# A change to a kernel

A Trainium2 kernel in raw Bass. Each change is traced through the code before it is run; then its result is given, and at the end why.

## The inputs

From the reference program:

~~~python
kernel_name = 'mk_seq_preln_d1_jaxref_r4_13ca23'
~~~

The reference program's inputs, by name, type and shape:

~~~text
L0_attn_x: float32 [8, 512, 256]
L0_attn_wq: float32 [256, 256]
L0_attn_wk: float32 [256, 256]
L0_attn_wv: float32 [256, 256]
L0_attn_wo: float32 [256, 256]
L0_attn_wg1: float32 [256, 128]
L0_attn_wg2: float32 [128, 256]
L0_attn_norm_w: float32 [256]
L0_ffn_centroids: float32 [8, 256]
L0_ffn_ln_g: float32 [8, 256]
L0_ffn_ln_b: float32 [8, 256]
L0_ffn_w1: float32 [8, 1024, 256]
L0_ffn_b1: float32 [8, 1024]
L0_ffn_w2: float32 [8, 256, 1024]
L0_ffn_b2: float32 [8, 256]
~~~

## The kernel

This version passes the check below. Parts that the changes do not touch are left out, as marked.

~~~python
from contextlib import ExitStack
from collections import namedtuple
import numpy as np
import concourse.bass as bass
from concourse import mybir
ALU = mybir.AluOpType
ACT = mybir.ActivationFunctionType
F32 = mybir.dt.float32
BF16 = mybir.dt.bfloat16
F32R = mybir.dt.float32r
I32 = mybir.dt.int32
U8 = mybir.dt.uint8
AX_X = mybir.AxisListType.X
P = 128
EPS = 1e-5
Step = namedtuple("Step", "half par of")
def before(s, n):
    v = s.par - n
    return Step(s.half + v // s.of, v % s.of, s.of)
def number(s):
    return s.half * s.of + s.par
def need(eng, sem, per, s, k):
    base = per * s.par + k + 1
    if not isinstance(s.half, int):
        eng.wait_ge(sem, s.half * (s.of * per) + base)
    elif s.of * per * s.half + base > 1:
        eng.wait_ge(sem, s.of * per * s.half + base)
def start_at_one(eng, sems):
    for s in sems:
        eng.sem_inc(s, 1)
def build_program(nc, x, wq, wk, wv, wo, wg1, wg2, norm_w, centroids_t, ln_g, ln_b, w1_t, b1, w2_t, b2, out):
    NSEQ, T, D = x.shape
    G1 = wg1.shape[1]
    E = b2.shape[0]
    F = w1_t.shape[1] // (E * (D // P))
    TJ = T // P
    DC = D // P
    H = D // P
    NCH = H * TJ
    FC = F // P
    N = NSEQ * T
    NT = N // P
    TILES = NT + E - 1
    TS = TILES + 1
    LEVELS = 7
    HALF = P // 2
    QSCALE = (2.0 * P) ** -0.5
    RW = 2 * D + 1
    SKIP = 2 * N
    SLOTS = 4
    PAIRS = NCH // 2
    LAST = (TILES - 1) // SLOTS
    assert D == 2 * P and T == 4 * P and G1 == P and NSEQ % 2 == 0 and E == 8
    rows = nc.dram_tensor("routed_rows", (N, RW), F32, kind="Internal").ap()
    ctx = ExitStack()
    with ctx:
        def sb(name, shape, dt):
            return ctx.enter_context(nc.sbuf_tensor(name, shape, dt))
        def sem(name):
            return ctx.enter_context(nc.semaphore(name))
        w1_sb = sb("w1_sb", [P, E * DC * F], F32)
        PHASE1_AB = 24576
        ARENA = 33808
# ... lines 64 to 66 left out
            def __init__(self, at, end):
                self.at, self.end = at, end
            def take(self, n):
                self.at += n
                assert self.at <= self.end, (self.at, self.end)
                return arena[:, self.at - n:self.at]
            def take_rounded(self, name, n):
                self.take(n)
                return nc.alloc_sbuf_tensor_at(name, [P, n], F32R, offset=arena_at + 4 * (self.at - n))[:, :]
# ... lines 76 to 103 left out
        mask_f = xn2[:, 0:LEVELS * 2 * HALF]
# ... lines 105 to 115 left out
        WIDE = NT * E
# ... lines 117 to 141 left out
        masks = sb("masks", [P, LEVELS * NCH * HALF], U8)
# ... lines 143 to 148 left out
        cent_sb = sb("cent_sb", [P, DC * E], F32)
# ... lines 150 to 168 left out
        bank_a = [ctx.enter_context(nc.psum_tensor(f"bank_a{i}", [P, 512], F32)) for i in range(2)]
        bank_l = [ctx.enter_context(nc.psum_tensor(f"bank_l{i}", [P, 512], F32)) for i in range(2)]
        bank_b = [ctx.enter_context(nc.psum_tensor(f"bank_b{i}", [P, 512], F32)) for i in range(2)]
        bank_c = [ctx.enter_context(nc.psum_tensor(f"bank_c{i}", [P, 512], F32)) for i in range(2)]
# ... lines 173 to 176 left out
        s_wvg = sem("wvg_loaded")
        s_wo_in = sem("wo_loaded")
        s_small = sem("small_loaded")
# ... lines 180 to 185 left out
        s_wo = sem("wo_scaled")
# ... lines 187 to 229 left out
        s_xn2t = sem("xn2t_ready")
# ... lines 231 to 257 left out
        s_mask = sem("mask_made")
        def tiles(buf, w=D):
            return buf.rearrange("p (j d) -> p j d", d=w)
        def tree(buf, l):
            n = H * T
            at = 0 if l == 0 else 2 * n - (2 * n >> l)
            return buf[:, at:at + (n >> l)]
        def halves(ap, l):
            return ap.rearrange("p (n two h) -> p n two h", two=2, h=2 ** l)
        def factor(buf, h, l, second):
            n = P >> (l + 1)
            return strided(tree(buf, l), h * TJ * 2 * n + 1 - second, [2 * n, TJ], [2, n], [0, 2 ** l])
        def strided(base, at, *dims):
            return bass.AP(base.tensor, base.offset + at, [list(base.ap[0]), *[list(d) for d in dims]])
        K_EVEN, Q_EVEN, Q_ODD, K_ODD = 0, P, 2 * P, 3 * P
        PAIR = 4 * P
        def keys(buf, h=None):
            n = PAIRS if h is None else PAIRS // H
            return strided(buf, 0 if h is None else h * n * PAIR, [PAIR, n], [K_ODD - K_EVEN, 2], [1, P])
        def queries(buf):
            return strided(buf, Q_EVEN, [PAIR, PAIRS], [1, 2 * P])
        def chunk(buf, h, c, which):
            at = (h * TJ // 2 + c // 2) * PAIR + which[c % 2]
            return buf[:, at:at + P]
        KEY, QUERY = (K_EVEN, K_ODD), (Q_EVEN, Q_ODD)
        def level_queries(buf, m, l):
            h = 2 ** l
            return strided(buf, m * PAIR + Q_EVEN + h, [Q_ODD - Q_EVEN - h, 2], [2 * h, P // (2 * h)], [1, h])
        def updated(buf, h, l, second):
            w = 2 ** l
            return strided(buf, h * TJ * 2 * P + second * (P + w), [2 * P, TJ], [2 * w, P // (2 * w)], [1, w])
        def mixed_from(buf, h, l, odd):
            w = 2 ** l
            return strided(buf, h * TJ * 2 * P + odd * (K_ODD + w), [PAIR, PAIRS // H], [2 * w, P // (2 * w)], [1, w])
        def mixed_to(buf, h, l, odd):
            w = 2 ** l
            return strided(buf, h * (PAIRS // H) * P + odd * w, [P, PAIRS // H], [2 * w, P // (2 * w)], [1, w])
        def picked(buf, l, odd):
            h = 2 ** l
            return strided(buf, P if odd else h, [2 * P, PAIRS], [2 * h, P // (2 * h)], [1, h])
        def split_chunks(ap):
            return ap.rearrange("p (m two s) -> p m two s", two=2, s=P)
        def packed(ap, l):
            return ap.rearrange("p (n h) -> p n h", h=2 ** l)
        x_t = x.rearrange("b (j p) d -> b p j d", p=P)
        rows_t = rows.rearrange("(b j p) r -> b p j r", p=P, j=TJ)
        def seq_rows(ap, s):
            if isinstance(s.half, int):
                return ap[number(s)]
            return ap[bass.ds(number(s), 1)].squeeze(0)
        def need_apart(eng, sem, per, s, k):
            need(eng, sem, per, s, k)
            eng.sem_inc(s_held, 1)
        def column(buf, t):
            if isinstance(t.half, int):
                return buf[:, number(t):number(t) + 1]
            return buf[:, bass.ds(number(t), 1)]
        def aff_of(c):
            if isinstance(c.half, int):
                return aff[:, number(c) * TJ * E:(number(c) + 1) * TJ * E]
            return aff[:, bass.ds(number(c) * (TJ * E), TJ * E)]
        def expert_of(t):
            if isinstance(t.half, int):
                return tile_expert[0:1, number(t):number(t) + 1]
            return tile_expert[0:1, bass.ds(number(t), 1)]
        def ones_wide():
            return ones[:, 0:1].broadcast_to([P, WIDE])
        def low_w2(eng, t, n):
            e = eng.value_load(expert_of(t), min_val=0, max_val=E - 1)
            need(eng, s_ye, 1, before(t, 2), 1)
            need(eng, s_wh, 2, t, n + 1)
            w = FC * D // 2
            eng.tensor_tensor(w2_low[t.par % 2][:, n * w:(n + 1) * w], w2_sb[:, bass.ds(e * (FC * D) + n * w, w)],
                              w2_high[t.par % 2][:, n * w:(n + 1) * w], ALU.subtract).then_inc(s_wl[n], 1)
        block = ctx.enter_context(nc.Block())
        def pipeline(eng, step):
            def at(i):
                a = Step(i // 2, i % 2, 2)
                step(a if i < NSEQ else None, before(a, 1) if 0 < i <= NSEQ else None, before(a, 2) if i > 1 else None,
                     before(a, -1) if i + 1 < NSEQ else None)
            for i in range(2):
                at(i)
            with eng.Fori(1, NSEQ // 2 - 1) as half:
                for par in range(2):
                    a = Step(half, par, 2)
                    step(a, before(a, 1), before(a, 2), before(a, -1))
            for i in range(NSEQ - 2, NSEQ + 2):
                at(i)
        def rounds(eng, turn):
            for i in range(SLOTS):
                turn(Step(0, i, SLOTS))
            with eng.Fori(1, LAST - 1) as r:
                for i in range(SLOTS):
                    turn(Step(r, i, SLOTS))
            for i in range((LAST - 1) * SLOTS, TILES):
                turn(Step(i // SLOTS, i % SLOTS, SLOTS))
        def exists(t):
            return not isinstance(t.half, int) or number(t) < TILES
        @block.sync
        def _(sp):
# ... lines 358 to 362 left out
            def step(a, b, c, nxt):
                if nxt is not None and b is not None:
                    need_apart(sp, s_xn, TJ, b, TJ)
                    sp.dma_start(tiles(x_sb[nxt.par]), seq_rows(x_t, nxt)).then_inc(s_x[nxt.par], 16)
# ... lines 367 to 369 left out
                if c is not None:
# ... lines 371 to 373 left out
                    sp.dma_start(seq_rows(rows_t, c), tiles(row_sb, RW)).then_inc(s_row_out, 16)
                if a is None and b is not None:
                    need(sp, s_o, 2, b, 2)
                    need(sp, s_og, 2, b, 2)
# ... lines 378 to 380 left out
            pipeline(sp, step)
            need(sp, s_y, 2, Step(NSEQ // 2 - 1, 1, 2), 2)
            sp.wait_ge(s_row_out, 16 * NSEQ + 16)
            sp.dma_start(b2_sb, b2.rearrange("e f -> (e f)").partition_broadcast(P)).then_inc(s_b2, 16)
        @block.gpsimd
        def _(pool):
            start_at_one(pool, [*s_ve.values(), *s_rstd.values(), s_tree, s_qk, s_q0, s_base, s_take, s_put, s_wl[1]])
            made = 0
            def own(ins):
                nonlocal made
                made += 1
                ins.then_inc(s_setup, 1)
                pool.wait_ge(s_setup, made)
# ... lines 394 to 402 left out
            def make_masks():
                pool.memset(mask_f, 1.0).then_inc(s_setup, 1)
                for side in range(2):
                    pool.wait_ge(s_setup, made + 1 + side * 2 * LEVELS)
                    for l in range(LEVELS):
                        h = 2 ** l
                        for odd in range(2):
                            at = (2 * l + odd) * HALF
                            view = mask_f[:, at:at + HALF].rearrange("p (n h) -> p n h", h=h)
                            sign = -1 if side else 1
                            pool.affine_select(out=view, in_=view, compare_op=ALU.is_ge, fill=0.0,
                                               base=(1 + odd) * h - 1 if side else -odd * h,
                                               pattern=[[-sign * 2 * h, HALF // h], [0, h]],
                                               channel_multiplier=sign).then_inc(s_setup, 1)
                pool.wait_ge(s_setup, made + 1 + 4 * LEVELS)
                pool.sem_inc(s_mask, 1)
            def norm(n, s):
                need_apart(pool, s_mom[n], TJ, s, TJ)
                pool.tensor_scalar(var_eps[n][:, :], mom[n][:, :, 1], EPS, None, ALU.add).then_inc(s_ve[n], 1)
                need(pool, s_ve[n], 1, s, 1)
                pool.tensor_tensor(rstd[n][:, :], var_eps[n][:, :], minus_half[:, :], ALU.pow).then_inc(s_rstd[n], 1)
            def step(a, b, c, nxt):
# ... lines 425 to 427 left out
                if a is not None:
                    dec = decay[a.par]
                    need(pool, s_f0, H, a, H)
                    need(pool, s_state, 5, before(a, 2), 5)
                    for l in range(1, LEVELS + 1):
                        if l > 1:
                            need(pool, s_tree, LEVELS, a, l - 1)
                        two = tree(dec, l - 1).rearrange("p (n two) -> p n two", two=2)
                        pool.tensor_tensor(tree(dec, l), two[:, :, 0], two[:, :, 1], ALU.mult).then_inc(s_tree, 1)
# ... lines 437 to 450 left out
                if c is not None:
                    need(pool, s_zn, TJ, c, 0)
                    norm("z", c)
                    need(pool, s_xn2, TJ, c, TJ)
                    pool.wait_ge(s_row_out, number(c) * 16 + 16)
                    pool.tensor_tensor(tiles(row_sb, RW)[:, :, D:2 * D], tiles(x1), tiles(xn2), ALU.add).then_inc(s_base, 1)
            norm("x", Step(0, 0, 2))
            make_masks()
            pipeline(pool, step)
            pool.wait_ge(s_aff, NSEQ + 1)
            made += 1 + 4 * LEVELS
            own(pool.iota(iota_r, pattern=[[1, P]], base=0, channel_multiplier=0, allow_small_or_imprecise_dtypes=True))
            own(pool.affine_select(out=below, in_=ones[:, :], compare_op=ALU.is_gt, fill=0.0, base=0,
# ... lines 464 to 467 left out
            def gather(t):
                p = t.par
                need(pool, s_yo, 1, before(t, SLOTS), 1)
                pool.tensor_copy(take_now[:, p:p + 1], column(take_idx, t)).then_inc(s_take, 1)
                need_apart(pool, s_take, 1, t, 1)
                pool.indirect_dma_start(out=gathered[p], out_offset=None, in_=rows,
                                        in_offset=bass.IndirectOffsetOnAxis(ap=take_now[:, p:p + 1], axis=0)).then_inc(s_rows[p], 16)
            def scatter(t):
                p = t.par
                if not isinstance(t.half, int) or t.half > 0:
                    pool.wait_ge(s_out[p], t.half * 16)
                pool.tensor_copy(put_now[:, p:p + 1], column(put_idx, t)).then_inc(s_put, 1)
                need_apart(pool, s_put, 1, t, 1)
                need_apart(pool, s_yo, 1, t, 1)
                pool.indirect_dma_start(out=out, out_offset=bass.IndirectOffsetOnAxis(ap=put_now[:, p:p + 1], axis=0),
                                        in_=y_out[p], in_offset=None, bounds_check=N - 1, oob_is_err=False).then_inc(s_out[p], 16)
            for p in range(SLOTS):
                gather(Step(0, p, SLOTS))
            low_w2(pool, Step(0, 0, SLOTS), 1)
            def turn(t):
                if exists(before(t, -1)):
                    low_w2(pool, before(t, -1), 1)
                if exists(before(t, -SLOTS)):
                    gather(before(t, -SLOTS))
                scatter(t)
# ... lines 493 to 496 left out
        def _(act):
            start_at_one(act, [s_mix, s_xn, s_f, s_on, s_xnt, s_k, s_qs, s_g1, s_v, s_gate, s_kt, s_ont, s_xn2, s_xn2t, s_aff, s_alpha, s_zn, s_xl, s_now, s_wh, s_hr])
            act.dma_start(wg1_sb.rearrange("p (c n) -> p c n", c=DC), wg1.rearrange("(c p) n -> p c n", p=P)).then_inc(s_wvg, 16)
            act.dma_start(wv_sb.rearrange("p (c n) -> p c n", c=DC), wv.rearrange("(c p) n -> p c n", p=P)).then_inc(s_wvg, 16)
            act.dma_start(wg2_sb, wg2).then_inc(s_wvg, 16)
            act.dma_start(wo_sb.rearrange("p (c n) -> p c n", c=DC), wo.rearrange("(c p) n -> p c n", p=P)).then_inc(s_wo_in, 16)
            act.dma_start(norm_col[:, :], norm_w).then_inc(s_wo_in, 16)
            act.dma_start(cent_sb[:, :], centroids_t).then_inc(s_small, 16)
            act.dma_start(g_col[:, :], ln_g).then_inc(s_small, 16)
            act.dma_start(b_col[:, :], ln_b).then_inc(s_small, 16)
            act.dma_start(b1_col[:, :], b1).then_inc(s_small, 16)
            for e in range(E):
                act.dma_start(w1_sb[:, e * DC * F:(e + 1) * DC * F], w1_t[:, e * DC * F:(e + 1) * DC * F]).then_inc(s_w1, 16)
            def copy(dst, src):
                return act.activation(dst, src, ACT.Copy)
            def mix(b, l, h):
                need(act, s_lev, H * LEVELS, b, H * (l - 1) + h + 1 if l > 0 else 0)
                if l == 0:
                    need(act, s_k, H, b, h + 1)
                for odd in range(2):
                    if l > 0:
                        need(act, s_up, 2 * H * LEVELS, b, 2 * (H * (l - 1) + h) + odd + 1)
                    copy(mixed_to(k_mix[l % 2], h, l, odd), mixed_from(kq[b.par], h, l, odd)).then_inc(s_mix, 1)
            def normed(n, dst, src, s, j, done):
                act.activation(dst, tiles(src)[:, j], ACT.Identity, bias=shift[n][:, j:j + 1],
                               scale=rstd[n][:, j:j + 1]).then_inc(done, 1)
            def x_norm(a):
                need(act, s_shift["x"], 1, a, 1)
                need(act, s_tp, DC, a, 0)
                for j in range(TJ):
                    normed("x", tiles(xn)[:, j], x_sb[a.par], a, j, s_xn)
            def xn_copy(a, i):
                need(act, s_tp, DC, a, i + 1)
                if i == 0:
                    need(act, s_gz, 2, a, 0)
                copy(xn_t[:, i * T:(i + 1) * T], bank_a[i][:, :]).then_inc(s_xnt, 1)
            def k_sigmoid(a, h):
                need(act, s_kz, H, a, h + 1)
                if h == 0:
                    need(act, s_k7, 1, before(a, 2), 1)
                act.activation(keys(kq[a.par], h), split_chunks(bank_a[h][:, :]), ACT.Sigmoid).then_inc(s_k, 1)
            def one_minus_k(a, h):
                if h == 0:
                    need(act, s_up, 2 * H * LEVELS, before(a, 2), 2 * H * LEVELS)
                need(act, s_k, H, a, h + 1)
                act.activation(split_chunks(tree(decay[a.par], 0)[:, h * T:(h + 1) * T]), keys(kq[a.par], h), ACT.Copy,
                               bias=1.0, scale=-1.0).then_inc(s_f, 1)
            def q_sigmoid(a, h):
                need(act, s_qz, H, a, h + 1)
                if h == 0:
                    need(act, s_qk, 1, a, 0)
                    need(act, s_q0, 1, a, 0)
                act.activation(q_raw[:, h * T:(h + 1) * T], bank_a[h][:, :], ACT.Sigmoid).then_inc(s_qs, 1)
            def o_norm(c, j):
                need(act, s_shift["o"], 1, c, 1)
                normed("o", tiles(o_sb)[:, j], o_sb, c, j, s_on)
            def o_copy(c, i):
                need(act, s_ot, DC, c, i + 1)
                if i == 0:
                    need(act, s_y, 2, c, 0)
                copy(o_t[:, i * T:(i + 1) * T], bank_c[i][:, :]).then_inc(s_ont, 1)
            def g1_copy(a):
                need(act, s_g1z, 1, a, 1)
                copy(g1_t, bank_a[0][:, :]).then_inc(s_g1, 1)
            def k_tok_copies(b):
                need(act, s_k7, 1, b, 1)
                need(act, s_kv, 2, b, 0)
                copy(k_tok[:, 0:512], bank_b[0][:, :]).then_inc(s_kt, 1)
                copy(k_tok[:, 512:768], bank_b[1][:, 0:256]).then_inc(s_kt, 1)
            def xn2_norm(c):
                need(act, s_shift["u"], 1, c, 1)
                need(act, s_base, 1, c, 0)
                need(act, s_stat["z"], TJ, c, 0)
                need(act, s_t2, DC, c, 0)
                for j in range(TJ):
                    normed("u", tiles(xn2)[:, j], x1, c, j, s_xn2)
            def xn2_copies(c):
                need(act, s_affz, 1, c, 0)
                for i in range(DC):
                    need(act, s_t2, DC, c, i + 1)
                    copy(xn2_t[:, i * T:(i + 1) * T], bank_c[i][:, :]).then_inc(s_xn2t, 1)
            def v_copy(a, i):
                if i == 0:
                    need(act, s_o, 2, before(a, 2), 2)
                need(act, s_vz, 2, a, i + 1)
                copy(v_sb[a.par][:, i * 512:(i + 1) * 512], bank_a[1 - i][:, :]).then_inc(s_v, 1)
            def gate_sigmoid(a, i):
                if i == 0:
                    need(act, s_og, 2, before(a, 2), 2)
                need(act, s_gz, 2, a, i + 1)
                act.activation(gate[a.par][:, i * 512:(i + 1) * 512], bank_a[1 - i][:, :], ACT.Sigmoid).then_inc(s_gate, 1)
            def affinities(c):
                need(act, s_affz, 1, c, 1)
                need(act, s_best, 1, c, 1)
                copy(aff_of(c), bank_c[0][:, 0:TJ * E]).then_inc(s_aff, 1)
                act.activation(tiles(row_sb, RW)[:, :, 2 * D], aff_best[:, :], ACT.Sigmoid).then_inc(s_alpha, 1)
            def zn_norm(c):
                need(act, s_shift["z"], 1, c, 1)
                act.wait_ge(s_row_out, number(c) * 16 + 16)
                for j in range(TJ):
                    normed("z", tiles(row_sb, RW)[:, j, 0:D], xn2, c, j, s_zn)
            def step(a, b, c, nxt):
                def of(s, f, *args):
                    if s is not None:
                        f(s, *args)
# ... lines 602 to 638 left out
                of(c, affinities)
            x_norm(Step(0, 0, 2))
            pipeline(act, step)
            act.wait_ge(s_small, 64)
            act.wait_ge(s_idx, 3)
            def gains(t):
                e = act.value_load(expert_of(t), min_val=0, max_val=E - 1)
                need(act, s_zt, 1, t, 1)
                need(act, s_h, 2, before(t, 2), 2)
                for i in range(DC):
                    act.activation(xl_t[t.par % 2][:, i * P:(i + 1) * P], bank_b[0][:, i * P:(i + 1) * P], ACT.Identity,
                                   bias=b_col[:, bass.ds(e * DC + i, 1)], scale=g_col[:, bass.ds(e * DC + i, 1)]).then_inc(s_xl, 1)
            def copy_w1(t, n):
                e = act.value_load(expert_of(t), min_val=0, max_val=E - 1)
                need(act, s_h, 2, before(t, 1), n + 1)
                w = slice(n * F // 2, (n + 1) * F // 2)
                src = w1_sb[:, bass.ds(e * (DC * F), DC * F)].rearrange("p (c f) -> p c f", c=DC)
                copy(w1_now.rearrange("p (c f) -> p c f", c=DC)[:, :, w], src[:, :, w]).then_inc(s_now, 1)
            def high_w2(t, n):
                e = act.value_load(expert_of(t), min_val=0, max_val=E - 1)
                need(act, s_ye, 1, before(t, 2), 1)
                w = FC * D // 2
                copy(w2_high[t.par % 2][:, n * w:(n + 1) * w], w2_sb[:, bass.ds(e * (FC * D) + n * w, w)]).then_inc(s_wh, 1)
            def relu(t):
                need(act, s_ye, 1, t, 0)
                for i in range(2):
                    need(act, s_hb, 2, t, i + 1)
                    w = slice(i * F // 2, (i + 1) * F // 2)
                    act.activation(h_high[:, w], h_sb[:, w], ACT.Relu).then_inc(s_hr, 1)
# ... lines 668 to 682 left out
            act.wait_ge(s_row_out, 16 * NSEQ + 16)
            t0, t1 = Step(0, 0, SLOTS), Step(0, 1, SLOTS)
            for n in range(2):
                copy_w1(t0, n)
# ... lines 687 to 694 left out
        def _(pe):
            start_at_one(pe, [s_tp, s_kz, s_qz, s_g1z, s_vz, s_gz, s_dz, s_lev, s_k7, s_kv, s_o, s_ot, s_y, s_t2, s_affz, s_zt, s_h, s_ye])
            def level(b, l, h):
                buf = kq[b.par]
                if l == 0:
                    need(pe, s_q0, 1, b, 1)
                need(pe, s_mix, 2 * H * LEVELS, b, 2 * (H * l + h + 1))
                need(pe, s_pick, 2 * LEVELS, b, 2 * max(l - 1, 0))
                for m in range(h * PAIRS // H, (h + 1) * PAIRS // H):
                    bank = bank_l[l % 2][:, m * P:(m + 1) * P].rearrange("p (two n h) -> p two n h", two=2, h=2 ** l)
                    ins = pe.matmul(bank, k_mix[l % 2][:, m * P:(m + 1) * P], level_queries(buf, m, l), start=True, stop=True)
                ins.then_inc(s_lev, 1)
            def transposes(a, i):
                need(pe, s_xn, TJ, a, TJ)
                need(pe, s_at0, H, a, 0)
                for j in range(TJ):
                    m = pe.transpose(bank_a[i][:, j * P:(j + 1) * P], tiles(xn)[:, j, i * P:(i + 1) * P], ident[:, :])
                m.then_inc(s_tp, 1)
            def channels(w, width, h, bank, i):
                return pe.matmul(bank[:, :], w[:, i * width + h * P:i * width + (h + 1) * P], xn_t[:, i * T:(i + 1) * T],
                                 start=(i == 0), stop=(i == DC - 1))
            def k_proj(a, h, i):
                need(pe, s_xnt, DC, a, max(h, i) + 1)
                m = channels(wk_sb, D, h, bank_a[h], i)
                if i == DC - 1:
                    m.then_inc(s_kz, 1)
            def q_proj(a, h, i):
                need(pe, s_k, H, a, h + 1)
                m = channels(wq_sb, D, h, bank_a[h], i)
                if i == DC - 1:
                    m.then_inc(s_qz, 1)
            def g1_proj(a):
                need(pe, s_q, H, a, 1)
                for i in range(DC):
                    m = channels(wg1_sb, G1, 0, bank_a[0], i)
                m.then_inc(s_g1z, 1)
            def v_proj(a, half):
                if half == 0:
                    need(pe, s_q, H, a, 2)
                else:
                    need(pe, s_g1, 1, a, 1)
                for j in range(2):
                    for i in range(DC):
                        t0 = i * T + (2 * half + j) * P
                        m = pe.matmul(bank_a[1 - half][:, j * D:(j + 1) * D], xn_t[:, t0:t0 + P], wv_sb[:, i * D:(i + 1) * D],
                                      start=(i == 0), stop=(i == DC - 1))
                m.then_inc(s_vz, 1)
            def gate_proj(a, half):
                need(pe, s_g1, 1, a, 1)
                need(pe, s_v, 2, a, half + 1)
                for j in range(2):
                    t0 = (2 * half + j) * P
                    m = pe.matmul(bank_a[1 - half][:, j * D:(j + 1) * D], g1_t[:, t0:t0 + P], wg2_sb[:, :], start=True, stop=True)
                m.then_inc(s_gz, 1)
            def diagonal(a, h):
                need(pe, s_qk, 1, a, 1)
                need(pe, s_gate, 2, a, h + 1)
                pe.matmul(bank_a[1 - h][:, :], ones[:, :], qk[:, h * T:(h + 1) * T], start=True, stop=True).then_inc(s_dz, 1)
            def k_transposes(b):
                need(pe, s_up, 2 * H * LEVELS, b, 2 * H * LEVELS)
                need(pe, s_og, 2, b, 0)
                for c in range(TJ - 1):
                    for h in range(H):
                        n = c * H + h
                        m = pe.transpose(bank_b[n // 4][:, n % 4 * P:(n % 4 + 1) * P],
                                         chunk(kq[b.par], h, c, KEY), ident[:, :])
                m.then_inc(s_k7, 1)
            def key_values(b):
                need(pe, s_v, 2, b, 2)
                for c in range(TJ - 1):
                    for h in range(H):
                        n = c * H + h
                        if n % 4 == 0:
                            need(pe, s_kt, 2, b, n // 4 + 1)
                        if n == 4:
                            m.then_inc(s_kv, 1)
                        m = pe.matmul(bank_b[n // 4][:, n % 4 * P:(n % 4 + 1) * P], k_tok[:, n * P:(n + 1) * P],
                                      v_sb[b.par][:, n * P:(n + 1) * P], start=True, stop=True)
                m.then_inc(s_kv, 1)
            def outputs(b, half, between=None):
                need(pe, s_pick, 2 * LEVELS, b, 2 * LEVELS)
                need(pe, s_state, 5, b, 5)
                for c in (2 * half, 2 * half + 1):
# ... lines 778 to 782 left out
                            pe.matmul(dst, chunk(kq[b.par], h, c, QUERY), state[:, n * P:(n + 1) * P], start=True, stop=False)
                        m = pe.matmul(dst, attn_t[b.par][:, t0:t0 + P], v_sb[b.par][:, c * D + h * P:c * D + (h + 1) * P],
                                      start=(c == 0), stop=True)
                        if (c % 2, h) == (1, H - 1):
                            m.then_inc(s_o, 1)
                        if between is not None:
                            between(2 * (c * H + h))
                            between(2 * (c * H + h) + 1)
            def o_transposes(c, i):
                need(pe, s_on, TJ, c, TJ)
                if i == 0:
                    need(pe, s_aff, 1, c, 0)
                    need(pe, s_best, 1, c, 0)
                else:
                    need(pe, s_xn2t, DC, c, 0)
                for j in range(TJ):
                    m = pe.transpose(bank_c[i][:, j * P:(j + 1) * P], tiles(o_sb)[:, j, i * P:(i + 1) * P], ident[:, :])
                m.then_inc(s_ot, 1)
            def out_proj(c, half, j):
                need(pe, s_ont, DC, c, DC)
                for i in range(DC):
                    t0 = i * T + (2 * half + j) * P
                    m = pe.matmul(bank_c[half][:, j * D:(j + 1) * D], o_t[:, t0:t0 + P], wo_sb[:, i * D:(i + 1) * D],
                                  start=(i == 0), stop=(i == DC - 1))
                if j == 1:
                    m.then_inc(s_y, 1)
            def xn2_transposes(c):
                need(pe, s_xn2, TJ, c, TJ)
                need(pe, s_x1, 2, c, 2)
                for i in range(DC):
                    for j in range(TJ):
                        m = pe.transpose(bank_c[i][:, j * P:(j + 1) * P], tiles(xn2)[:, j, i * P:(i + 1) * P], ident[:, :])
                    m.then_inc(s_t2, 1)
            def affinity(c, n):
                j, i = n // DC, n % DC
                if n == 0:
                    need(pe, s_xn2t, DC, c, DC)
                m = pe.matmul(bank_c[0][:, j * E:(j + 1) * E], xn2_t[:, i * T + j * P:i * T + (j + 1) * P],
                              cent_sb[:, i * E:(i + 1) * E], start=(i == 0), stop=(i == DC - 1))
                if n == DC * TJ - 1:
                    m.then_inc(s_affz, 1)
            def step(a, b, c, nxt):
                def of(s, f, *args):
                    if s is not None:
                        f(s, *args)
                of(b, level, 0, 0)
                of(a, transposes, 0)
                of(a, transposes, 1)
                of(b, level, 0, 1)
                of(a, k_proj, 0, 0)
                of(b, level, 1, 0)
                of(a, k_proj, 0, 1)
                of(b, level, 1, 1)
                of(a, k_proj, 1, 0)
                of(b, level, 2, 0)
                of(a, k_proj, 1, 1)
                of(b, level, 2, 1)
                of(a, q_proj, 0, 0)
                of(b, level, 3, 0)
                of(a, q_proj, 0, 1)
                of(b, level, 3, 1)
                of(c, o_transposes, 0)
                of(c, o_transposes, 1)
                of(b, level, 4, 0)
                of(a, q_proj, 1, 0)
                of(b, level, 4, 1)
                of(c, out_proj, 0, 0)
                of(b, level, 5, 0)
                of(c, out_proj, 0, 1)
                of(b, level, 5, 1)
                of(c, out_proj, 1, 0)
                of(b, level, 6, 0)
                of(c, out_proj, 1, 1)
                of(b, level, 6, 1)
                of(a, q_proj, 1, 1)
                of(b, k_transposes)
                of(a, g1_proj)
                of(b, key_values)
                of(a, v_proj, 0)
                of(a, v_proj, 1)
                of(a, gate_proj, 0)
                if a is None:
                    of(b, outputs, 0)
                    of(b, outputs, 1)
                    of(c, xn2_transposes)
                    for n in range(DC * TJ):
                        of(c, affinity, n)
                    return
                of(c, xn2_transposes)
                of(a, gate_proj, 1)
                of(a, diagonal, 0)
                if b is not None:
                    outputs(b, 0, None if c is None else lambda n: affinity(c, n))
                of(a, diagonal, 1)
                of(b, outputs, 1)
            pe.wait_ge(s_const, 1)
            pe.wait_ge(s_wqk, 32)
            pe.wait_ge(s_wvg, 48)
            pe.wait_ge(s_wo, DC)
            pe.wait_ge(s_small, 64)
            pipeline(pe, step)
            pe.wait_ge(s_r, 5)
            pe.wait_ge(s_const, 2)
            pe.matmul(bank_a[0][:, 0:WIDE], below, onehot, start=True, stop=True)
            pe.matmul(bank_a[1][:, 0:WIDE], ones[:, :], onehot, start=True, stop=True).then_inc(s_rank, 1)
            for g in range(4):
                pe.wait_ge(s_hot, g + 4)
                for t in range(g * NT // 4, (g + 1) * NT // 4):
                    m = pe.matmul(bank_b[1][:, 0:3 * TS], lo_hot[:, t * P:(t + 1) * P], hi_hot[:, t * 3 * TS:(t + 1) * 3 * TS],
                                  start=(t == 0), stop=(t == NT - 1))
            m.then_inc(s_inv, 1)
            def z_transposes(t):
                p = t.par
                pe.wait_ge(s_rows[p], t.half * 16 + 16)
                need(pe, s_xl, DC, t, 0)
                for i in range(DC):
                    m = pe.transpose(bank_b[0][:, i * P:(i + 1) * P], gathered[p][:, i * P:(i + 1) * P], ident[:, :])
                m.then_inc(s_zt, 1)
            def up(t):
                need(pe, s_xl, DC, t, DC)
                for k in range(FC):
                    if k % 4 == 0:
                        need(pe, s_hb, 2, before(t, 1), k // 4 + 1)
                        need(pe, s_now, 2, t, k // 4 + 1)
                    for i in range(DC):
                        m = pe.matmul(bank_a[k // 4][:, k % 4 * P:(k % 4 + 1) * P], w1_now[:, i * F + k * P:i * F + (k + 1) * P],
                                      xl_t[t.par % 2][:, i * P:(i + 1) * P], start=(i == 0), stop=(i == DC - 1))
                    if k % 4 == 3:
                        m.then_inc(s_h, 1)
            def down(t):
                p = t.par % 2
                need(pe, s_yb, 1, before(t, 2), 1)
                for k in range(FC):
                    if k % 4 == 0:
                        need(pe, s_hr, 2, t, k // 4 + 1)
                        need(pe, s_hl, 2, t, k // 4 + 1)
                        need(pe, s_wh, 2, t, k // 4 + 1)
                        need(pe, s_wl[k // 4], 1, t, 1)
                    for n, (h, w) in enumerate(((h_low, w2_high), (h_high, w2_low), (h_high, w2_high))):
                        m = pe.matmul(bank_c[p][:, 0:D], h[:, k * P:(k + 1) * P], w[p][:, k * D:(k + 1) * D],
                                      start=(k == 0 and n == 0), stop=(k == FC - 1 and n == 2))
                m.then_inc(s_ye, 1)
            pe.wait_ge(s_idx, 3)
            pe.wait_ge(s_w1, 16 * E)
            z_transposes(Step(0, 0, SLOTS))
            z_transposes(Step(0, 1, SLOTS))
            up(Step(0, 0, SLOTS))
            pe.wait_ge(s_w2, 16 * E)
            def turn(t):
                if exists(before(t, -1)):
                    up(before(t, -1))
                if exists(before(t, -2)):
                    z_transposes(before(t, -2))
                down(t)
            rounds(pe, turn)
        @block.vector
        def _(dve):
            start_at_one(dve, [*s_stat.values(), *s_mom.values(), *s_shift.values(), s_f0, s_q, s_up, s_pick, s_state, s_og,
                               s_x1, s_at0, s_best, s_hb, s_wl[0], s_hl, s_yb, s_yo])
            def sums(n, src, js):
                for j in js:
                    dve.bn_stats(stat[n][:, j, :], tiles(src)[:, j]).then_inc(s_stat[n], 1)
            def moments(n, s):
                for j in range(TJ):
                    need_apart(dve, s_stat[n], TJ, s, j + 1)
                    dve.bn_aggr(mom[n][:, j, :], stat[n][:, j, :]).then_inc(s_mom[n], 1)
            def stats(n, src, s):
                sums(n, src, range(TJ))
                moments(n, s)
            def shifts(n, s):
                need(dve, s_rstd[n], 1, s, 1)
                dve.scalar_tensor_tensor(out=shift[n][:, :], in0=mom[n][:, :, 0], scalar=-1.0, in1=rstd[n][:, :],
                                         op0=ALU.mult, op1=ALU.mult).then_inc(s_shift[n], 1)
            def x_stats(a):
                dve.wait_ge(s_x[a.par], a.half * 16 + 16)
                stats("x", x_sb[a.par], a)
            def update(b, l, h):
                need(dve, s_lev, H * LEVELS, b, H * l + h + 1)
                if l > 0:
                    need(dve, s_tree, LEVELS, b, l)
                    need(dve, s_up, 2 * H * LEVELS, b, 2 * (H * (l - 1) + h + 1))
                for second in range(2):
                    half = updated(kq[b.par], h, l, second)
                    dve.tensor_tensor(half, half, factor(decay[b.par], h, l, second), ALU.mult).then_inc(s_up, 1)
            def pick(b, l):
                if l == 0:
                    need_apart(dve, s_at0, H, b, H)
                else:
                    need_apart(dve, s_pick, 2 * LEVELS, b, 2 * l)
                for odd in range(2):
                    m0 = (2 * l + odd) * PAIRS * HALF
                    mask = masks[:, m0:m0 + PAIRS * HALF].rearrange("p (m n h) -> p m n h", m=PAIRS, h=2 ** l)
                    scores = bank_l[l % 2][:, :].rearrange("p (m two s) -> p m two s", m=PAIRS, two=2)[:, :, odd, :]
                    dve.copy_predicated(picked(attn_t[b.par], l, odd), mask, scores.rearrange("p m (n h) -> p m n h", h=2 ** l)).then_inc(s_pick, 1)
            def attn_diagonal(a, h):
                need(dve, s_o, 2, before(a, 2), 2)
                need(dve, s_dz, H, a, h + 1)
                dve.tensor_tensor(attn_t[a.par][:, h * T:(h + 1) * T].rearrange("p (n t) -> p n t", t=P),
                                  bank_a[1 - h][:, :].rearrange("p (n t) -> p n t", t=P),
                                  ident[:, :].unsqueeze(1).broadcast_to([P, TJ, P]), ALU.mult).then_inc(s_at0, 1)
            def largest(c):
                need(dve, s_affz, 1, c, 1)
                need(dve, s_alpha, 1, c, 0)
                dve.tensor_reduce(aff_best[:, :], bank_c[0][:, 0:TJ * E].rearrange("p (j e) -> p j e", e=E), AX_X,
                                  ALU.max).then_inc(s_best, 1)
            def decays(a, h):
                need(dve, s_f, H, a, h + 1)
                f = tree(decay[a.par], 0)[:, h * T:(h + 1) * T]
                dve.scalar_tensor_tensor(out=f, in0=f, scalar=0.5, in1=f, op0=ALU.is_equal,
                                         op1=ALU.subtract).then_inc(s_f0, 1)
            def q_mult(a, h):
                need(dve, s_qs, H, a, h + 1)
                dve.tensor_tensor(q_raw[:, h * T:(h + 1) * T], bank_a[h][:, :], q_raw[:, h * T:(h + 1) * T],
                                  ALU.mult).then_inc(s_q, 1)
            def residual(c, half):
                need(dve, s_y, 2, c, half + 1)
                if half == 0:
                    dve.wait_ge(s_xres, number(c) * 16 + 16)
                    need(dve, s_base, 1, c, 0)
                w = slice(half * 512, half * 512 + 512)
                dve.tensor_tensor(x1[:, w], bank_c[half][:, :], x_res[:, w], ALU.add).then_inc(s_x1, 1)
            def states(b):
                need(dve, s_kv, 2, b, 1)
                f7 = tree(decay[b.par], LEVELS)
                dve.tensor_copy(state[:, 0:D], bank_b[0][:, 0:D]).then_inc(s_state, 1)
                for c in range(1, TJ - 1):
# ... lines 1009 to 1018 left out
            def gating(b, i):
                if i == 0:
                    need(dve, s_gate, 2, b, 2)
                    need(dve, s_ot, DC, b, 0)
                need(dve, s_o, 2, b, i + 1)
                w = slice(i * 512, i * 512 + 512)
                dve.scalar_tensor_tensor(out=o_sb[:, w], in0=bank_b[i][:, :], scalar=QSCALE, in1=gate[b.par][:, w],
                                         op0=ALU.mult, op1=ALU.mult).then_inc(s_og, 1)
            def step(a, b, c, nxt):
                def of(s, f, *args):
                    if s is not None:
                        f(s, *args)
                def output(b, largest_of=None, diagonal_of=None):
                    of(diagonal_of, attn_diagonal, 0)
                    of(b, gating, 0)
                    if b is not None:
                        need(dve, s_og, 2, b, 1)
                        sums("o", o_sb, (0, 1))
                    of(largest_of, largest)
                    of(diagonal_of, attn_diagonal, 1)
                    of(b, gating, 1)
                def level(l):
                    of(b, update, l, 0)
                    if l > 0:
                        of(b, pick, l - 1)
                    of(b, update, l, 1)
# ... lines 1045 to 1050 left out
                if c is not None:
                    need(dve, s_on, TJ, c, 0)
                    shifts("o", c)
                level(2)
                level(3)
                of(a, decays, 0)
                level(4)
                of(a, decays, 1)
                level(5)
                of(a, q_mult, 0)
                level(6)
                of(b, pick, 6)
                if c is not None:
                    residual(c, 0)
                    residual(c, 1)
                of(a, q_mult, 1)
                if c is not None:
                    need(dve, s_x1, 2, c, 2)
                    stats("u", x1, c)
                if a is None:
                    of(b, states)
                    if c is not None:
                        need(dve, s_xn2, TJ, c, 0)
                        shifts("u", c)
                    of(b, output)
                    if c is not None:
                        need(dve, s_xn2, TJ, c, TJ)
                        stats("z", xn2, c)
                        need(dve, s_zn, TJ, c, 0)
                        shifts("z", c)
                        largest(c)
                    return
                if c is not None:
                    need(dve, s_xn2, TJ, c, 0)
                    shifts("u", c)
                of(nxt, x_stats)
                of(b, states)
                if c is not None:
                    need(dve, s_xn2, TJ, c, TJ)
                    stats("z", xn2, c)
                if nxt is not None:
                    need(dve, s_xn, TJ, nxt, 0)
                    shifts("x", nxt)
                if c is not None:
                    need(dve, s_zn, TJ, c, 0)
                    shifts("z", c)
                output(b, c, a)
            dve.wait_ge(s_wo_in, 32)
            for i in range(DC):
                dve.tensor_scalar(wo_sb[:, i * D:(i + 1) * D], wo_sb[:, i * D:(i + 1) * D], norm_col[:, i:i + 1], None,
                                  ALU.mult).then_inc(s_wo, 1)
            x_stats(Step(0, 0, 2))
            shifts("x", Step(0, 0, 2))
            dve.wait_ge(s_mask, 1)
            dve.tensor_copy(masks[:, :].rearrange("p (l m s) -> p l m s", m=PAIRS, s=HALF),
                            mask_f.rearrange("p (l s) -> p l s", s=HALF).unsqueeze(2).broadcast_to([P, 2 * LEVELS, PAIRS, HALF])).then_inc(s_mask, 1)
            dve.wait_ge(s_mask, 2)
            pipeline(dve, step)
            done = 0
            def own(ins):
                nonlocal done
                done += 1
                ins.then_inc(s_r, 1)
                dve.wait_ge(s_r, done)
            def te(ap):
                return ap.rearrange("p (t e) -> p t e", e=E)
            def over_t(ap):
                return ap.unsqueeze(1).broadcast_to([P, NT, E])
            def over_e(ap):
                return ap.unsqueeze(2).broadcast_to([P, NT, E])
            dve.wait_ge(s_aff, NSEQ + 1)
            dve.wait_ge(s_zn, TJ * NSEQ + 1)
            dve.wait_ge(s_base, NSEQ + 1)
            own(dve.tensor_reduce(aff_max, te(aff[:, :]), AX_X, ALU.max))
            own(dve.tensor_tensor(te(is_max), te(aff[:, :]), over_e(aff_max), ALU.is_equal))
            own(dve.scalar_tensor_tensor(out=te(is_max), in0=te(is_max), scalar=-float(E), in1=over_t(iota_e[:, :]),
                                         op0=ALU.mult, op1=ALU.add))
            own(dve.tensor_reduce(first, te(is_max), AX_X, ALU.min))
            own(dve.scalar_tensor_tensor(out=te(onehot), in0=over_t(iota_e[:, :]), scalar=-float(E), in1=over_e(first),
                                         op0=ALU.add, op1=ALU.is_equal))
            dve.wait_ge(s_rank, 1)
            own(dve.tensor_copy(count_e.rearrange("p (e t) -> p t e", e=E), te(bank_a[1][:, 0:WIDE])))
            own(dve.tensor_tensor_scan(out=cum_e, data0=ones_wide(), data1=count_e, initial=0.0, op0=ALU.mult, op1=ALU.add))
            upto = small[:, 0:E]
            n_e = small[:, E:2 * E]
            prior = small[:, 2 * E:3 * E]
            n_up = small[:, 3 * E:4 * E]
            nt_e = small[:, 4 * E:5 * E]
            t_upto = small[:, 5 * E:6 * E]
            off = small[:, 6 * E:7 * E]
            own(dve.tensor_copy(upto, cum_e.rearrange("p (e t) -> p e t", e=E)[:, :, NT - 1]))
            own(dve.tensor_reduce(n_e, count_e.rearrange("p (e t) -> p e t", e=E), AX_X, ALU.add))
            own(dve.tensor_tensor(prior, upto, n_e, ALU.subtract))
            own(dve.tensor_scalar(n_up, n_e, float(P - 1), None, ALU.add))
            own(dve.tensor_copy(ntile_i[:, 0:E], n_up))
            own(dve.tensor_scalar(ntile_i[:, E:2 * E], ntile_i[:, 0:E], 7, None, ALU.arith_shift_right))
            own(dve.tensor_copy(nt_e, ntile_i[:, E:2 * E]))
            own(dve.tensor_tensor_scan(out=t_upto, data0=ones[:, 0:E], data1=nt_e, initial=0.0, op0=ALU.mult, op1=ALU.add))
            own(dve.tensor_tensor(off, t_upto, nt_e, ALU.subtract))
            own(dve.scalar_tensor_tensor(out=off, in0=off, scalar=float(P), in1=prior, op0=ALU.mult, op1=ALU.subtract))
            own(dve.tensor_tensor(cum_e, cum_e, count_e, ALU.subtract))
            own(dve.tensor_tensor(te(place), te(bank_a[0][:, 0:WIDE]), cum_e.rearrange("p (e t) -> p t e", e=E), ALU.add))
# ... lines 1153 to 1161 left out
            wide = [P, NT, TS]
            dve.tensor_tensor(hot[:, :, 0, :], iota_t[:, :].unsqueeze(1).broadcast_to(wide), hi_f.unsqueeze(2).broadcast_to(wide),
                              ALU.is_equal).then_inc(s_hot, 1)
            dve.wait_ge(s_hot, 1)
            dve.tensor_scalar(hot[:, :, 1, :], hot[:, :, 0, :], iota_p[:, 0:1], None, ALU.mult).then_inc(s_hot, 1)
            dve.tensor_tensor(hot[:, :, 2, :], hot[:, :, 0, :], iota_t[:, 0:NT].unsqueeze(2).broadcast_to(wide),
                              ALU.mult).then_inc(s_hot, 1)
            dve.wait_ge(s_const, 2)
            lo3 = lo_hot.rearrange("p (t r) -> p t r", r=P)
            for g in range(4):
                n = NT // 4
                dve.tensor_tensor(lo3[:, g * n:(g + 1) * n], iota_r.unsqueeze(1).broadcast_to([P, n, P]),
                                  lo_f[:, g * n:(g + 1) * n].unsqueeze(2).broadcast_to([P, n, P]), ALU.is_equal).then_inc(s_hot, 1)
            own(dve.tensor_tensor(ge_f[:, 0:TS * (E - 1)].rearrange("p (s e) -> p s e", e=E - 1),
                                  iota_t[:, :].unsqueeze(2).broadcast_to([P, TS, E - 1]),
                                  t_upto[:, 0:E - 1].unsqueeze(1).broadcast_to([P, TS, E - 1]), ALU.is_ge))
            own(dve.tensor_reduce(texp_f, ge_f[:, 0:TS * (E - 1)].rearrange("p (s e) -> p s e", e=E - 1), AX_X, ALU.add))
            dve.tensor_copy(tile_expert[:, :], texp_f).then_inc(s_idx, 1)
# ... lines 1180 to 1188 left out
            def bias_h(t, n):
                e = dve.value_load(expert_of(t), min_val=0, max_val=E - 1)
                need(dve, s_hl, 2, t, 0)
                need(dve, s_h, 2, t, n + 1)
                b = b1_col[:, bass.ds(e * FC + n * FC // 2, FC // 2)]
                dve.tensor_tensor(h_sb[:, n * 512:(n + 1) * 512].rearrange("p (k t) -> p k t", t=P),
                                  bank_a[n][:, :].rearrange("p (k t) -> p k t", t=P),
                                  b.unsqueeze(2).broadcast_to([P, FC // 2, P]), ALU.add).then_inc(s_hb, 1)
            def low_h(t):
                for n in range(2):
                    need(dve, s_hr, 2, t, n + 1)
                    w = slice(n * F // 2, (n + 1) * F // 2)
                    dve.scalar_tensor_tensor(out=h_low[:, w], in0=h_sb[:, w], scalar=0.0, in1=h_high[:, w],
                                             op0=ALU.max, op1=ALU.subtract).then_inc(s_hl, 1)
            def finish(t):
                p = t.par
                e = dve.value_load(expert_of(t), min_val=0, max_val=E - 1)
                need(dve, s_ye, 1, t, 1)
                need(dve, s_yo, 1, t, 0)
                dve.tensor_tensor(y_sb, bank_c[p % 2][:, 0:D], b2_sb[:, bass.ds(e * D, D)], ALU.add).then_inc(s_yb, 1)
                need(dve, s_yb, 1, t, 1)
                if not isinstance(t.half, int) or t.half > 0:
                    dve.wait_ge(s_out[p], t.half * 16)
                dve.scalar_tensor_tensor(out=y_out[p], in0=y_sb, scalar=gathered[p][:, 2 * D:2 * D + 1],
                                         in1=gathered[p][:, D:2 * D], op0=ALU.mult, op1=ALU.add).then_inc(s_yo, 1)
            def turn(t):
                one = before(t, -1) if exists(before(t, -1)) else None
                low_h(t)
                if one is not None:
                    bias_h(one, 0)
                if not isinstance(t.half, int) or number(t) > 0:
                    finish(before(t, 1))
                if one is not None:
                    bias_h(one, 1)
                    low_w2(dve, one, 0)
            for n in range(2):
                bias_h(Step(0, 0, SLOTS), n)
            low_w2(dve, Step(0, 0, SLOTS), 0)
            rounds(dve, turn)
            finish(Step(LAST, (TILES - 1) % SLOTS, SLOTS))
def kernel(**inputs):
    import concourse.bacc as bacc
    from concourse.bass_utils import run_bass_kernel_spmd
    def columns(a):
        n, d = a.shape
        return a.reshape(n, d // P, P).transpose(2, 0, 1).reshape(P, -1)
    def odd_reversed(a):
        a = a.reshape(-1, 2, P, a.shape[-1])
        return np.stack([a[:, 0], a[:, 1, ::-1]], axis=1)
    g = {k.replace("L0_", ""): np.asarray(v) for k, v in inputs.items()}
    E, F, D = g["ffn_w1"].shape
# ... lines 1240 to 1251 left out
    args = [nc.dram_tensor(k, v.shape, mybir.dt.from_np(v.dtype), kind="ExternalInput").ap() for k, v in arrays.items()]
    shape = g["attn_x"].shape
    out = nc.dram_tensor("out", (shape[0] * shape[1], shape[2]), F32, kind="ExternalOutput").ap()
# ... lines 1255 to 1258 left out
~~~

## The check

Each version is built for the chip and then run in the instruction-level simulator with its race detector on. The run must end, and the outputs must be finite and agree with the reference within bounds. A version can fail by a data race, a semaphore race, a deadlock, NaN or inf, wrong values, a read of memory that it has not written, or a refusal by the build. The simulator fills memory that was never written with NaN and refuses most reads of bytes that still belong to an earlier tile.

## Change 1, to the kernel above

~~~diff
--- before.py
+++ after.py
@@ -825,6 +825,9 @@
                 def of(s, f, *args):
                     if s is not None:
                         f(s, *args)
+                if b is not None and isinstance(b.half, int) and number(b) == 0:
+                    pe.wait_ge(s_wo, DC)
+                    pe.wait_ge(s_small, 64)
                 of(b, level, 0, 0)
                 of(a, transposes, 0)
                 of(a, transposes, 1)
@@ -856,6 +859,8 @@
                 of(b, level, 6, 1)
                 of(a, q_proj, 1, 1)
                 of(b, k_transposes)
+                if b is None:
+                    pe.wait_ge(s_wvg, 48)
                 of(a, g1_proj)
                 of(b, key_values)
                 of(a, v_proj, 0)
@@ -877,9 +882,6 @@
                 of(b, outputs, 1)
             pe.wait_ge(s_const, 1)
             pe.wait_ge(s_wqk, 32)
-            pe.wait_ge(s_wvg, 48)
-            pe.wait_ge(s_wo, DC)
-            pe.wait_ge(s_small, 64)
             pipeline(pe, step)
             pe.wait_ge(s_r, 5)
             pe.wait_ge(s_const, 2)
@@ -1095,16 +1097,17 @@
                     need(dve, s_zn, TJ, c, 0)
                     shifts("z", c)
                 output(b, c, a)
+                if b is None:
+                    dve.wait_ge(s_mask, 1)
+                    dve.tensor_copy(masks[:, :].rearrange("p (l m s) -> p l m s", m=PAIRS, s=HALF),
+                                    mask_f.rearrange("p (l s) -> p l s", s=HALF).unsqueeze(2).broadcast_to([P, 2 * LEVELS, PAIRS, HALF])).then_inc(s_mask, 1)
+                    dve.wait_ge(s_mask, 2)
+            x_stats(Step(0, 0, 2))
+            shifts("x", Step(0, 0, 2))
             dve.wait_ge(s_wo_in, 32)
             for i in range(DC):
                 dve.tensor_scalar(wo_sb[:, i * D:(i + 1) * D], wo_sb[:, i * D:(i + 1) * D], norm_col[:, i:i + 1], None,
                                   ALU.mult).then_inc(s_wo, 1)
-            x_stats(Step(0, 0, 2))
-            shifts("x", Step(0, 0, 2))
-            dve.wait_ge(s_mask, 1)
-            dve.tensor_copy(masks[:, :].rearrange("p (l m s) -> p l m s", m=PAIRS, s=HALF),
-                            mask_f.rearrange("p (l s) -> p l s", s=HALF).unsqueeze(2).broadcast_to([P, 2 * LEVELS, PAIRS, HALF])).then_inc(s_mask, 1)
-            dve.wait_ge(s_mask, 2)
             pipeline(dve, step)
             done = 0
             def own(ins):
~~~

### Trace

1. The diff, hunk by hunk.
   - PE `step`: new `wait_ge(s_wo, DC)` and `wait_ge(s_small, 64)` when `b` is sequence 0.
   - PE `step`: new `wait_ge(s_wvg, 48)` before `g1_proj` when `b is None`.
   - PE prologue: the three waits on `s_wvg`, `s_wo` and `s_small` go. Those on `s_const` and `s_wqk` stay.
   - DVE `step`: the copy `mask_f` -> `masks`, with both `s_mask` waits, now sits at the end of a step with `b is None`.
   - DVE prologue: `x_stats`/`shifts` of sequence 0 move ahead of the scaling of `wo_sb`, and the mask copy leaves.

2. When do the new guards fire? `pipeline` calls `at(0)` with a = (0,0) and b, c None. `at(1)` has a = (0,1) and b = `before(a,1)` = (0,0), so `number(b)` = 0 with an int half. The `Fori` steps have b with a loop-valued half, so `isinstance(b.half, int)` is false and `number(b) == 0` is never evaluated. The last four calls have i = NSEQ-2 to NSEQ+1. `b` is None again at i = NSEQ+1, because `0 < i <= NSEQ` is false. So the PE guard on `s_wo`/`s_small` fires once, at i = 1. The PE `s_wvg` guard fires at i = 0 and i = NSEQ+1. At the second, the printed increments are three DMAs of 16 each, 48 in total, already reached, so it passes through.

3. Does the DVE mask block run twice? At i = NSEQ+1 `a is None`, and the DVE step executes `return` after `largest(c)`, before the new block. It therefore runs only at i = 0. A second `wait_ge(s_mask, 1)` with a copy of an `xn2` then holding real data would have spoiled `masks`. That return closes it.

4. Weights on PE at i = 0. `transposes` reads `xn` and `ident`, behind `s_xn` and the kept `s_const` wait. `k_proj` and `q_proj` read `wk_sb` and `wq_sb`, behind the kept `s_wqk` wait of 32. Next comes the new wait, then `g1_proj` (`wg1_sb`), `v_proj` (`wv_sb`) and `gate_proj` (`wg2_sb`). The three loads each add 16 to `s_wvg`, and 48 is the whole sum, which by the Trainium skill's DMA page is the point where all data has landed. `diagonal` reads `ones` and `qk`, none of the delayed weights.

5. `wo_sb` and `cent_sb`. Their readers are `out_proj(c, ...)` and `affinity(c, ...)`, and `c` exists only for i > 1. PE meets `s_wo >= DC` (2) and `s_small >= 64` at i = 1, earlier in its own program. `s_wo` rises once for each of the DC scalings, and `s_small` gets 16 from each of four loads. Both values are complete totals, so no partial completion meets them.

6. DVE prologue order. `x_stats(0,0)` waits `s_x[0] >= 16`, does `bn_stats` and `bn_aggr` with their `s_stat` waits, and `shifts` waits `s_rstd["x"]` from Pool. Pool calls `norm("x", Step(0, 0, 2))` before `make_masks`, and that needs only `s_mom` from DVE. The scaling then waits `s_wo_in >= 32`, from two ACT-issued DMAs at the start of ACT. No data is shared between the statistics and `wo_sb`/`norm_col`. ACT issues those loads before `x_norm` waits on `s_shift`, so no cycle forms.

7. Can DVE stall in step 0 before the mask copy in a way Pool needs undone? Pool after `norm` runs `make_masks`, whose waits are on `s_setup`, incremented by Pool's own instructions. It then does `sem_inc(s_mask, 1)` and enters its pipeline. DVE no longer stops at `s_mask` first, so it can reach `decays`, `q_mult` and `x_stats(nxt)` while Pool still makes masks. Those wait on ACT and PE products. `shifts("x", nxt)` waits for Pool's later `norm`, which comes after `make_masks`. Pool needs nothing from the mask copy in the printed lines. PE at i = 0 needs `s_q` from `q_mult`, ahead of the copy, and `s_at0` from `attn_diagonal`, also ahead. ACT's needs in step 0 are likewise served before it. The wait chain is acyclic as far as printed; the remaining Pool and ACT step lines are left out.

8. Bytes of `mask_f`. It is `xn2[:, 0:896]`, since 7*2*64 = 896. The copy reads these now later, at the end of step 0. Who overwrites them in between? The question is `xn2_norm(c)`, the printed writer of `xn2`. It needs `s_shift["u"]` for c = 0: with the start value 1 and s = (0,0), `need` asks for 0 + 0 + 1 + 1 = 2, if the half-0 rule is read so.

9. Correction to step 8: `base = per * s.par + k + 1` = 0 + 1 + 1 = 2 is right, and the value starts at 1, so a real `shifts("u", 0)` increment is needed. DVE issues that at i = 2. Before it DVE has passed `wait_ge(s_mask, 2)`, whose second increment is attached to the copy and fires on completion. ACT's overwrite is thus ordered after the copy's read. PE and Pool only read `xn2` in printed code, at c, also i >= 2. Any other alias of these bytes would be in omitted allocation lines.

10. Bytes of `masks`. The copy writes 14*4*64 = 3584 bytes per partition, equal to 7*8*64. The readers are `pick(b, l)` on DVE, first at i = 1. The DVE is not safe for a same-engine read behind a write without a wait, as the Trainium skill's Vector page warns, but `wait_ge(s_mask, 2)` stands between them. The operand shapes and dtypes of the copy are the former ones, in SBUF.

11. `s_mask` counts. Pool makes 1 after the last `s_setup` wait of `make_masks`. DVE waits 1, then copies and adds 1, then waits 2. Only one increment can satisfy each wait, and the DVE increment cannot precede Pool's because of the first wait. No semaphore race.

12. Neighbours and waits lost. Before the copy DVE has `attn_diagonal(a, 1)`, which writes `attn_t`, disjoint from `mask_f` and `masks`. After it, step 1 begins with its own `need` calls. Moving `x_stats(nxt)` ahead of the mask wait rewrites `stat["x"]` and `mom["x"]`. Pool's reading of the old `mom["x"]` ended before `s_rstd`, which DVE waited on in the first `shifts`. ACT's reading of `shift["x"]` is held by `need(dve, s_xn, TJ, nxt, 0)`: par 1 gives 4 + 0 + 1 = 5 against a start of 1, so four `x_norm` passes must end. This closes without the moved wait.

13. Weighing. The riskiest new access is the late read of `mask_f` inside `xn2`; `dve.wait_ge(s_mask, 2)`, followed in order by `shifts("u", c)`, closes it against ACT's overwrite. The second danger, a repeat at i = NSEQ+1, is closed by the early `return`. Each delayed PE wait still precedes the first reader of its weights. No fault was found in the printed lines, and the forecast is a pass.

Verdict before the run: it passes the check (chance of passing: 91 in 100).

### Result

The version passed the check.

## Why change 1 passed

A near version failed with a data race:

~~~text
RaceCondition: Single-core race (core 0)
READ(cent_sb) without proper synchronization with prior op WRITE(cent_sb) that updates small_loaded to 16, but this READ only waited on small_loaded >= 0. The prior op is SDMA packets on HWDGE queue of Activation (qActDynamicHW) engines 0,1,2,3,4,5,6,7,8,9,10,11,12,13,14,15 (#5 on engine 0).
Prior Instruction I-1324 : ACT DMACopy out=[dt.float32@cent_sb_set:[[16, 128], [1, 16]]] in=[dt.float32@centroids_set:[[16, 128], [1, 16]]] queue=qActDynamicHW mode=Copy oob_is_err=True cce_op=AluOpType.bypass single_packet=False ant_dge_precooked=True  update:S[small_loaded]+=16
[cut]
~~~

From that version to this one:

~~~diff
--- before.py
+++ after.py
@@ -826,5 +826,5 @@
                     if s is not None:
                         f(s, *args)
-                if c is not None and isinstance(c.half, int) and number(c) == 0:
+                if b is not None and isinstance(b.half, int) and number(b) == 0:
                     pe.wait_ge(s_wo, DC)
                     pe.wait_ge(s_small, 64)
~~~

The easiest place to break is the PE guard for `wo_sb` and `cent_sb`. Their readers, `out_proj(c, ...)` and `affinity(c, ...)`, first run at i = 2. When NSEQ exceeds 4, that step lies inside `eng.Fori(1, NSEQ // 2 - 1)`. There, with NSEQ = 8 in this kernel, `a = Step(half, par, 2)` and `before(a, 2)` carry a loop-valued half, so no int test on `c` can catch sequence 0. The later unrolled steps start with `c` at NSEQ - 4.

This version tests `b`. At i = 1, unrolled by `for i in range(2)`, `b` is `Step(0, 0, 2)`, so `pe.wait_ge(s_wo, DC)` and `pe.wait_ge(s_small, 64)` run before the loop. 64 is the sum of four loads of 16, and PE's program order covers every later reader.

The near version differs only in testing `c`. Its message reports a READ of `cent_sb` that "only waited on small_loaded >= 0": the guard was never emitted for that read. The reader is likely the matmul in `affinity`, since the message does not name it. The deciding rule, how `pipeline` builds its steps, comes from the code; that the read needs the wait comes from the message.

The moved mask copy is safe because `dve.wait_ge(s_mask, 2)` precedes `shifts("u", c)`, which `xn2_norm` needs before it overwrites those bytes.

The trace in hindsight. Steps 2 and 5 decided it: the `b` guard fires at i = 1, ahead of the first `c`. They did not say why a guard on `c` would fail.
Step 7, "PE at i = 0 needs ... `s_at0` from `attn_diagonal`", is false: the base is 1 and `need` emits no wait; at i = 1 it asks for 3. Step 7, "Those wait on ACT and PE products", is false for `x_stats(nxt)`, which waits on `s_x`, a DMA semaphore.
Step 9, "PE and Pool only read xn2", is false: `make_masks` writes `mask_f`, ordered by `s_mask`.
Step 12, "four `x_norm` passes", is loose: it is one `x_norm` call whose loop makes four increments, 1 to 5.
Steps 7, 9 and 12 leaned on left-out lines. The pass settles their doubts in simulation only; the chip is not run.

To carry over. When a one-time wait moves into a software-pipelined step behind an `isinstance(..., int)` test, check that the chosen stage variable takes sequence 0 in an unrolled call, before the first reader, and not inside the hardware loop.
